# A change to a kernel

A Trainium2 kernel in raw Bass. Each change is traced through the code before it is run; then its result is given, and at the end why.

## The inputs

From the reference program:

~~~python
kernel_name = 'mk_sandwich_d1_jaxref_r8_2447eb'
_drawn_inputs = setup_inputs
def setup_inputs(seed: int=0):
    np.random.seed(seed)
    _w = jnp.asarray
    def _L0_attn_setup():
        import jax, jax.numpy as jnp
        import numpy as np
        EMBED_DIM = 256
        N_HEADS = 16
        HEAD_DIM = EMBED_DIM // N_HEADS
        B, T = (2, 256)
        def rope(x, pos):
            half = HEAD_DIM // 2
            freqs = 10000.0 ** (-jnp.arange(half, dtype=jnp.float32) / half)
            theta = pos[:, None].astype(jnp.float32) * freqs[None, :]
            sin = jnp.sin(theta)[None, None, :, :]
            cos = jnp.cos(theta)[None, None, :, :]
            x1 = x[..., 0::2]
            x2 = x[..., 1::2]
            return jnp.concatenate([x1 * cos - x2 * sin, x1 * sin + x2 * cos], axis=-1)
        key = jax.random.key(seed)
        k1, k2, k3, k4, k5 = jax.random.split(key, 5)
        bound_qkv = 1.0 / np.sqrt(EMBED_DIM)
        return {'x': jax.random.normal(k1, (B, T, EMBED_DIM), dtype=jnp.float32), 'w_qkv': jax.random.uniform(k2, (3 * EMBED_DIM, EMBED_DIM), minval=-bound_qkv, maxval=bound_qkv), 'b_qkv': jax.random.uniform(k3, (3 * EMBED_DIM,), minval=-bound_qkv, maxval=bound_qkv), 'w_out': jax.random.uniform(k4, (EMBED_DIM, EMBED_DIM), minval=-bound_qkv, maxval=bound_qkv), 'b_out': jax.random.uniform(k5, (EMBED_DIM,), minval=-bound_qkv, maxval=bound_qkv)}
    _L0_attn_in = _L0_attn_setup()
    def _L0_ffn_setup():
        import jax, jax.numpy as jnp
        import numpy as np
        B, S, D, H = (4, 256, 256, 1024)
        def fwht(x):
            orig_shape = x.shape
            n = orig_shape[-1]
            x = x.reshape(-1, n)
            h = 1
            while h < n:
                xb = x.reshape(-1, n // (2 * h), 2, h)
                a = xb[:, :, 0, :]
                b = xb[:, :, 1, :]
                x = jnp.stack([a + b, a - b], axis=2).reshape(-1, n)
                h *= 2
            scale = jnp.asarray(1.0 / np.sqrt(n), dtype=x.dtype)
            return (x * scale).reshape(orig_shape)
        key = jax.random.key(seed)
        kx, k1, k2, k3 = jax.random.split(key, 4)
        x = jax.random.normal(kx, (B, S, D), dtype=jnp.float32)
        W1 = jax.random.normal(k1, (H, D), dtype=jnp.float32) * (1.0 / np.sqrt(D))
        W2 = jax.random.normal(k2, (D, H), dtype=jnp.float32) * (1.0 / np.sqrt(H))
        W3 = jax.random.normal(k3, (H, D), dtype=jnp.float32) * (1.0 / np.sqrt(D))
        return {'x': x, 'W1': W1, 'W2': W2, 'W3': W3}
    _L0_ffn_in = _L0_ffn_setup()
    _d = {'L0_attn_x': _L0_attn_in['x'], 'L0_attn_w_qkv': _L0_attn_in['w_qkv'], 'L0_attn_b_qkv': _L0_attn_in['b_qkv'], 'L0_attn_w_out': _L0_attn_in['w_out'], 'L0_attn_b_out': _L0_attn_in['b_out'], 'L0_ffn_W1': _L0_ffn_in['W1'], 'L0_ffn_W2': _L0_ffn_in['W2'], 'L0_ffn_W3': _L0_ffn_in['W3']}
    _x0 = _d['L0_attn_x']
    _d['L0_attn_x'] = jax.random.normal(jax.random.fold_in(jax.random.key(seed), 1), (4, 512, 256), dtype=_x0.dtype)
    del _x0
    return _d
def setup_inputs(seed=0):
    import zlib
    import numpy as np
    out = dict(_drawn_inputs(seed))
    spreads = {}
    factors = {}
    for name, (base, spread) in spreads.items():
        noise = np.random.default_rng([zlib.crc32(name.encode()), seed]).standard_normal(out[name].shape)
        drawn = base * np.exp(spread * noise) if base else spread * noise
        out[name] = jnp.asarray(drawn.astype(out[name].dtype))
    for name, factor in factors.items():
        out[name] = (out[name] * factor).astype(out[name].dtype)
    return out
~~~

## The kernel

This version passes the check below. Parts that the changes do not touch are left out, as marked.

~~~python
from contextlib import ExitStack
import concourse.bass as bass
from concourse import mybir
F32 = mybir.dt.float32
F32R = mybir.dt.float32r
BF16 = mybir.dt.bfloat16
ALU = mybir.AluOpType
ACT = mybir.ActivationFunctionType
AX = mybir.AxisListType
BATCHES, TOKENS, DIM, HIDDEN, HEADS = 4, 512, 256, 1024, 16
HEAD = DIM // HEADS
P = 128
TILES = TOKENS // P
CH = DIM // P
HCH = HIDDEN // P
PAIRS = HEADS // 2
GROUPS = HEADS // 4
HALF = HEAD // 2
EPS = 1e-5
X_BANK = [0, 1, 2, 5]
H_BANK = [5, 3, 5, 3]
N_BANK = [5, 7, 5, 7]
Y_BANK = [6, 4]
# ... lines 24 to 48 stand in the diff
FIRST_MIX = "e0 c0 q0 e1 c1 q1 r0 q2 t0 r1 e2 c2 q3 t1 e3 c3 r2 t2 r3 t3".split()
MIX_LAST = """o0 o1 d0 d1 n0 n1 l0 l1 o2 d2 y0 s0 n2 o3 y1 l2 d3 s1 n3 y2 v0 l3 y3 s2 s3 v1 R0 R1 w0 R2 R3 w1 N0
    N1 N2 N3 H0 L0 H1 L1 H2 L2 H3 L3 u0 u1 u2 u3""".split()
def feed_forward_steps(units_after):
    steps, units = [], iter(range(N_UNITS if units_after else 0))
    early = 0
    def some(n):
        nonlocal early
        for _ in range(n):
            steps.append(("unit", next(units), 0))
            early += 1
# ... lines 60 to 72 left out
            steps.append(("gate", a, 0))
    rest = [("unit", n, 0) for n in units]
    z = [("z", 0, 0), ("z", 0, 1), ("ln_z", 0, 0), ("z", 0, 2), ("z", 0, 3), ("ln_z", 0, 1)]
# ... lines 76 to 90 stand in the diff
         "z0": range(2), "z1": range(2, 4)}
LN_STEPS = {n: 2 * len(r) + 1 for n, r in NORMS.items()}
def layer_kernel(nc, x, w_qkv, b_qkv, w_out, b_out, w1, w3, w2, rope, hadamard, eye, mask, selector, out):
    ctx = ExitStack()
    with ctx:
        def sb(name, shape, dt=F32):
            return ctx.enter_context(nc.sbuf_tensor(name, shape, dt))
        def sem(name):
            return ctx.enter_context(nc.semaphore(name))
        wqkv_s = sb("wqkv_s", [P, 2, CH, 3 * DIM], F32R)
        wo_s = sb("wo_s", [P, 2, CH, DIM], F32R)
        w1_s = sb("w1_s", [P, 2, CH, HIDDEN], F32R)
        w3_s = sb("w3_s", [P, 2, CH, HIDDEN], F32R)
        w2_s = sb("w2_s", [P, 2, HCH, DIM], F32R)
        bias_s = sb("bias_s", [P, 4 * DIM], F32R)
        sixty_fourth = sb("sixty_fourth", [P, P], F32R)
        rope_t = sb("rope_t", [P, TILES, 2, 2 * HALF])
        ident = sb("ident", [P, P])
# ... lines 109 to 116 stand in the diff
            sb(name, [P, words])
            def place(tensor, shape, dt=F32, word=0):
                words_used = 1
                for n in shape[1:]:
                    words_used *= n
                assert word + words_used // (2 if dt == BF16 else 1) <= words
                return nc.alloc_sbuf_tensor_at(tensor, shape, dt, offset=start + 4 * word)
            return place
        place = arena("attend_arena", PROBS * P_COLS)
        probs = place("probs", [P, PROBS, P_COLS])
        qk_s = place("qk_s", [P, 2, 4, TOKENS], F32R)
        qk_b = place("qk_b", [P, 2, 512], word=4096)
        rot = place("rot", [P, 2, 512], word=5120)
        rot_s = place("rot_s", [P, 512], word=6144)[:, :]
        gate = place("gate", [P, 2, TOKENS], word=6656)
        hid_s = place("hid_s", [P, 2, 2, TOKENS], F32R, word=7680)
        raw_bias = place("raw_bias", [P, 4 * DIM], word=9216)[:, :]
        bias_h = place("bias_h", [P, 4 * DIM], F32R, word=10240)[:, :]
        raw_wqkv = place("raw_wqkv", [P, CH * 3 * DIM], word=6656)[:, :]
        raw_wo = place("raw_wo", [P, CH * DIM], word=8192)[:, :]
# ... lines 137 to 144 stand in the diff
        o_t = sb("o_t", [P, GROUPS, TOKENS])
        xa = sb("xa", [P, TILES, DIM])
        xy = sb("xy", [P, 2, TILES, DIM])
# ... lines 148 to 155 stand in the diff
        minus_half = sb("minus_half", [P, TILES])
        spare = sb("spare", [P, 1])
        rstd = {n: sb("rstd_" + n, [P, TILES]) for n in ("x", "y", "h", "z")}
        shift = {n: sb("shift_" + n, [P, TILES]) for n in ("x", "y", "h", "z")}
        scratch = nc.dram_tensor("qk_scratch", [2, 2 * DIM, TOKENS], F32, kind="Internal").ap()
        q_words, k_words = q_t[:, :, :].bitcast(F32), k_t[:, :, :].bitcast(F32)
        ps = ctx.enter_context(nc.psum_tensor("ps", [P, 8, 512], F32))
        names = """x_in w_qkv_in eye_in selector_in bias_in const_in w2_in w_in xr_in
            scratch_in scratch_in_late qk_in qk_in_late out_sent
            split_h split_l w2_h w2_l made_sel zeroed eyes_made half_made mask_made bias_h bias_l had_made
            transformed transformed_h transformed_l ones_made
# ... lines 167 to 173 stand in the diff
        S = {n: sem("s_" + n) for n in names}
        block = ctx.enter_context(nc.Block())
        def bank(n, cols=512):
            return ps[:, n, 0:cols]
        def triple(eng, o, lhs, rhs, first, last, skip=False):
            for n, (i, j) in enumerate(((0, 0), (0, 1), (1, 0))):
                ins = eng.matmul(o, lhs(i), rhs(j), start=first and n == 0, stop=last and n == 2,
                                 skip_group_check=skip)
            return ins
        @block.sync
        def _(sp):
            def load_x(b):
                xv = x[bass.ds(b * TOKENS, TOKENS), :].rearrange("(t p) d -> p t d", p=P)
                sp.dma_start(xa[:, :, :], xv).then_inc(S["x_in"], 16)
            def load_xr(b):
                xv = x[bass.ds(b * TOKENS, TOKENS), :].rearrange("(t p) d -> p t d", p=P)
                sp.dma_start(xr, xv).then_inc(S["xr_in"], 16)
            def pack_qk(b, early_send):
                def halves(half):
                    return slice(half * TOKENS // 2, (half + 1) * TOKENS // 2)
                def send(half):
                    for s, done in ((0, "qk_h"), (1, "qk_l")):
                        sp.wait_ge(S[done], b * TILES + (half + 1) * TILES // 2)
                        sp.dma_start(scratch[s, :, halves(half)].rearrange("(c p) t -> p c t", p=P),
                                     qk_s[:, s, :, halves(half)].bitcast(F32))\
                          .then_inc(S["scratch_in" if half == 0 else "scratch_in_late"], 16)
# ... lines 200 to 220 stand in the diff
                else:
                    fetch_q(0)
# ... lines 223 to 225 left out
            def store(b):
                for half in range(2):
                    tiles = slice(2 * half, 2 * half + 2)
# ... lines 229 to 235 stand in the diff
            sp.dma_start(ident[:, :], eye).then_inc(S["eye_in"], 16)
            sp.dma_start(raw_bias[:, 0:3 * DIM], b_qkv.partition_broadcast(P)).then_inc(S["bias_in"], 16)
            sp.dma_start(raw_bias[:, 3 * DIM:], b_out.partition_broadcast(P)).then_inc(S["bias_in"], 16)
            sp.dma_start(had, hadamard).then_inc(S["const_in"], 16)
            sp.dma_start(raw_w2.rearrange("p (c n) -> p c n", c=HCH),
                         w2.rearrange("(c p) n -> p c n", p=P)).then_inc(S["w2_in"], 16)
            sp.dma_start(rope_t[:, :, :, :].rearrange("p t a b -> p t (a b)"),
                         rope.rearrange("(t p) a -> p t a", p=P)).then_inc(S["const_in"], 16)
            sp.dma_start(mask_f, mask).then_inc(S["const_in"], 16)
# ... lines 245 to 251 stand in the diff
            load_xr(0)
            pack_qk(1, EARLY_SEND[1])
            for b in range(1, BATCHES - 1):
                load_x(b + 1)
                store(b - 1)
                sp.wait_ge(S["out_sent"], b * 32)
# ... lines 258 to 260 left out
            sp.wait_ge(S["out_sent"], (BATCHES - 1) * 32)
            load_xr(BATCHES - 1)
            store(BATCHES - 1)
            sp.wait_ge(S["out_sent"], 32 * BATCHES)
        @block.tensor
        def _(pe):
            def turn_x(b, t):
                pe.wait_ge(S["norm_x"], b * TILES + t + 1)
                for c in range(CH):
                    ins = pe.transpose(ps[:, X_BANK[t], c * P:c * P + P], xa[:, t, c * P:c * P + P], ident[:, :])
                ins.then_inc(S["turned_x"], 1)
            def qkv(b, t):
# ... lines 273 to 284 left out
                for c in range(CH):
                    triple(pe, ps[:, 2, 0:DIM], lhs(c), lambda s: wqkv_s[:, s, c, 2 * DIM:3 * DIM], c == 0, False)
                pe.matmul(ps[:, 2, 0:DIM], sixty_fourth[:, :], bias_s[:, 2 * DIM:3 * DIM], start=False, stop=True)\
                  .then_inc(S["v_done"], 1)
            def turn_qk(b, t):
                pe.wait_ge(S["rotated"], b * TILES + t + 1)
                if t >= 1:
                    pe.wait_ge(S["qk_l"], b * TILES + t)
                for c in range(4):
# ... lines 294 to 334 stand in the diff
                    if g == 0:
                        pe.wait_ge(S["norm_z"], b * TILES + TILES)
                    pe.wait_ge(S["masked"], b * HEADS + 4 * g + 4)
                    if g >= 2:
                        pe.wait_ge(S["o_copied"], b * GROUPS + g - 1)
                for j in range(4):
                    h = 4 * g + j
                    ins = pe.matmul(ps[32 * j:32 * j + 32, 6 + g % 2, kt * P:TOKENS], v_t[:, kt, h, :],
                                    probs[:, h % PROBS, KEY_COL[kt]:KEY_COL[kt] + TOKENS - kt * P],
                                    start=(kt == 0), stop=(kt == TILES - 1), skip_group_check=True)
# ... lines 345 to 355 stand in the diff
                        pe.wait_ge(S["exp_done"], b * HEADS + HEADS)
                        for t in range(TILES):
# ... lines 358 to 360 left out
            def turn_o(b, t):
# ... lines 362 to 365 left out
                for g in range(GROUPS):
                    ins = pe.transpose(ps[:, 3 + t % 2, g * P:g * P + P], o_t[:, g, t * P:t * P + P], ident[:, :])
                ins.then_inc(S["turned_o"], 1)
            def turn_n(b, t):
# ... lines 370 to 372 left out
                for c in range(CH):
                    ins = pe.transpose(ps[:, N_BANK[t], c * P:c * P + P], y[:, t, c * P:c * P + P], ident[:, :])
                ins.then_inc(S["turned_n"], 1)
            def out_product(b, t):
# ... lines 377 to 383 left out
                pe.matmul(o, sixty_fourth[:, :], bias_s[:, 3 * DIM:4 * DIM], start=False, stop=t % 2 == 1,
                          skip_group_check=True).then_inc(S["y_done"], 1)
            def turn_h(b, t):
# ... lines 387 to 389 left out
                for c in range(CH):
                    ins = pe.transpose(ps[:, H_BANK[t], c * P:c * P + P], y[:, t, c * P:c * P + P], ident[:, :])
                ins.then_inc(S["turned_h"], 1)
# ... lines 393 to 409 left out
            def up(b, a, i):
                half, n = i // 2, i % 2
                if a == 0 and n == 0:
                    pe.wait_ge(S["xt2_l"], b * TILES + 2 * half + 2)
# ... lines 414 to 416 left out
                for k in range(CH):
                    ins = triple(pe, ps[:, 2 * (a % 2) + n, c], lambda s: w[:, s, k, a * P:a * P + P],
                                 lambda s: xt2[:, s, k, c], k == 0 and half == 0, k == CH - 1 and half == 1, skip=True)
                if i == 3:
                    ins.then_inc(S["up_done"], 1)
            def down(b, a, t):
                if t == 0:
                    pe.wait_ge(S["hid_l"], b * HCH + a + 1)
                ins = triple(pe, ps[:, 6 + t // 2, (t % 2) * DIM:(t % 2) * DIM + DIM],
                             lambda s: hid_s[:, a % 2, s, t * P:t * P + P], lambda s: w2_s[:, s, a, :],
                             a == 0 and t % 2 == 0, a == HCH - 1 and t % 2 == 1, skip=True)
                if a == HCH - 1 and t == TILES // 2 - 1:
                    ins.then_inc(S["down_half"], 1)
                if t == TILES - 1:
                    ins.then_inc(S["down_done"], 1)
# ... lines 432 to 439 left out
            def transform(c):
                for i in range(HCH):
                    sign = bin(i & c).count("1") % 2
                    for s in range(2):
                        ins = pe.matmul(ps[:, c // 2, (c % 2) * DIM:(c % 2) * DIM + DIM], had_s[:, sign, :],
                                        w2_s[:, s, i, :], start=(c % 2 == 0 and i == 0 and s == 0),
                                        stop=(c % 2 == 1 and i == HCH - 1 and s == 1), skip_group_check=True)
                ins.then_inc(S["transformed"], 1)
# ... lines 448 to 450 left out
            pe.wait_ge(S["split_l"], 1)
            pe.wait_ge(S["bias_h"], 2)
            pe.wait_ge(S["bias_l"], 1)
            mix(-1, FIRST_MIX)
            pe.wait_ge(S["had_made"], 2)
            pe.wait_ge(S["w2_l"], 1)
            pe.wait_ge(S["v_copied"], TILES)
            for c in range(HCH):
# ... lines 459 to 470 stand in the diff
            for b in range(BATCHES - 1):
                attend(b, True)
                mix(b, MIX)
# ... lines 474 to 478 left out
        def _(act):
            def high(b, t, turned, src, dst, done):
                act.wait_ge(S[turned], b * TILES + t + 1)
                act.activation(dst, src, ACT.Copy).then_inc(S[done], 1)
# ... lines 483 to 488 left out
            def copy_qkv(b, t):
# ... lines 490 to 493 left out
                act.activation(qk_b[:, t % 2, :], bank(t % 2), ACT.Copy).then_inc(S["qk_copied"], 1)
                act.wait_ge(S["v_done"], b * TILES + t + 1)
                act.activation(v_t[:, t, :, 0:HEAD], ps[:, 2, 0:DIM].rearrange("p (h d) -> p h d", h=HEADS), ACT.Copy)\
                   .then_inc(S["v_copied"], 1)
            def exps(b, h):
                if h >= PROBS:
                    act.wait_ge(S["pv_done"], b * GROUPS + (h - PROBS) // 4 + 1)
                act.wait_ge(S["st_done"], b * HEADS + h + 1)
                src = ps[:, 3 * (h % 2):3 * (h % 2) + 3, :].rearrange("p a n -> p (a n)")[:, 0:P_COLS]
# ... lines 503 to 508 left out
            def hid_high(b, a):
                act.wait_ge(S["hidden"], b * HCH + a + 1)
                if a >= 2:
# ... lines 512 to 529 stand in the diff
                    if m[0] == "q":
                        copy_qkv(b + 1, t)
                    elif m[0] == "r":
                        qk_high(b + 1, t)
                    elif m[0] == "n":
                        high(b, t, "turned_n", two(ps[:, N_BANK[t], 0:DIM]), xt2[:, 0, :, t * P:t * P + P], "on_h")
                    elif m == "N0":
                        act.activation(spare[:, :], minus_half[:, 0:1], ACT.Silu)
                    elif m[0] == "H":
                        high(b, t, "turned_h", two(ps[:, H_BANK[t], 0:DIM]), xt2[:, 0, :, t * P:t * P + P], "xt2_h")
                    elif m == "u3":
                        silu(b, 0)
            def feed_forward(b, steps):
                for kind, n, i in steps:
                    if kind == "up" and i == 3:
                        silu(b, n)
                    elif kind == "gate":
                        hid_high(b, n)
                        if n == HCH - 1:
                            act.activation(spare[:, :], minus_half[:, 0:1], ACT.Exp)
                    elif kind == "unit":
                        score_unit(b + 1, n, UNIT_BANKS)
# ... lines 552 to 562 stand in the diff
            act.activation(bias_h, raw_bias, ACT.Copy).then_inc(S["bias_h"], 1)
            act.activation(bias_s[0:P // 2, :], raw_bias[0:P // 2, :], ACT.Copy)
            act.wait_ge(S["eye_in"], 16)
            act.activation(sixty_fourth[:, :], ident[:, :], ACT.Identity, scale=0.0, bias=2.0 / P).then_inc(S["bias_h"], 1)
# ... lines 567 to 569 left out
            act.activation(w2_s[:, 0, :, :].rearrange("p c n -> p (c n)"), raw_w2, ACT.Copy).then_inc(S["w2_h"], 1)
            mix(-1, FIRST_MIX)
            act.wait_ge(S["w_in"], 48)
# ... lines 573 to 582 stand in the diff
                                   ps[:, 0:4, :].rearrange("p a n -> p (a n)"), ACT.Copy, scale=W2_SCALE)\
                       .then_inc(S["transformed_h"], 1)
            def iteration(b, order, steps):
                for h in range(HEADS):
                    exps(b, h)
                if order is MIX:
                    for t in range(TILES):
                        xt_high(b + 1, t)
                mix(b, order)
# ... lines 592 to 597 left out
        def _(pool):
            def root(b, which):
# ... lines 600 to 607 left out
                if which[0] == "z":
                    pool.wait_ge(S["ln_" + which], 2 * b + 1)
                    pool.tensor_tensor(s, s, shift["y"][:, tiles], ALU.add).then_inc(S["ln_" + which], 1)
            def rope_products(b, t):
# ... lines 612 to 617 left out
                for e in range(2):
                    ins = pool.tensor_tensor(o[:, :, e, :], src[:, :, 1 - e, :],
                                             tab[:, 1, e, :].unsqueeze(1).broadcast_to([P, 2 * HEADS, HALF]), ALU.mult)
                ins.then_inc(S["roped_s"], 1)
            def hid_low(b, a):
                pool.wait_ge(S["hid_h"], b * HCH + a + 1)
# ... lines 624 to 634 stand in the diff
                head = probs[:, h % PROBS, :]
                v = bass.AP(tensor=head.tensor, offset=head.offset, ap=[head.ap[0], [512, 3], [1, P]])
# ... lines 637 to 639 left out
                pool.affine_select(out=v, in_=v, compare_op=ALU.is_ge, fill=0.0, base=0,
                                   pattern=[[1, P]], channel_multiplier=-1).then_inc(S["masked"], 1)
            def iteration(b, order, steps):
                for h in range(HEADS):
# ... lines 644 to 649 stand in the diff
                    elif m[0] in "vw":
                        root(b, {"v": "y", "w": "h"}[m[0]] + m[1])
                for kind, n, i in steps:
                    if kind == "gate":
                        hid_low(b, n)
                    elif kind == "unit":
                        max_low(b + 1, n)
                    elif kind == "ln_z":
# ... lines 658 to 664 stand in the diff
                if m[0] == "e":
                    rope_products(0, int(m[1]))
            for n, (w, raw) in enumerate(((wo_s, raw_wo), (w3_s, raw_w3))):
                pool.wait_ge(S["split_h"], n + 3)
                pool.tensor_tensor(w[:, 1, :, :].rearrange("p c n -> p (c n)"), raw,
                                   w[:, 0, :, :].rearrange("p c n -> p (c n)").bitcast(F32), ALU.subtract)\
                    .then_inc(S["split_l"], 1)
            for n in range(N_UNITS):
                max_low(0, n)
            for b in range(BATCHES - 1):
                iteration(b, MIX, STEPS)
            iteration(BATCHES - 1, MIX_LAST, STEPS_LAST)
        @block.vector
        def _(dve):
            def tile_stats(which, t, src):
                dve.bn_stats(stats[which][:, t - NORMS[which][0], :], src).then_inc(S["var_" + which], 1)
            def variance(b, which):
                done, tiles, steps = S["var_" + which], len(NORMS[which]), LN_STEPS[which]
                for n in range(tiles):
                    dve.wait_ge(done, b * steps + n + 1)
                    dve.bn_aggr(mv[which][:, n, :], stats[which][:, n, :]).then_inc(done, 1)
                dve.wait_ge(done, b * steps + 2 * tiles)
                dve.tensor_scalar(mv[which][:, :, 1], mv[which][:, :, 1], EPS, None, ALU.add).then_inc(done, 1)
            def low(b, t, ready, src, h, dst, done):
                dve.wait_ge(S[ready], b * TILES + t + 1)
                dve.tensor_tensor(dst, src, h.bitcast(F32), ALU.subtract).then_inc(S[done], 1)
# ... lines 691 to 695 left out
            def qk_low(b, t):
                c = slice(t * P, t * P + P)
                low(b, t, "qk_h", two(ps[:, 7, :]), qk_s[:, 0, :, c], qk_s[:, 1, :, c], "qk_l")
            def rope_cos(b, t):
                dve.wait_ge(S["qk_copied"], b * TILES + t + 1)
                if t >= 2:
                    dve.wait_ge(S["turned_qk"], b * TILES + t - 1)
                dve.tensor_tensor(rot[:, t % 2, :].rearrange("p (h e) -> p h e", e=HEAD),
                                  qk_b[:, t % 2, :].rearrange("p (h e) -> p h e", e=HEAD),
                                  rope_t[:, t, 0, :].unsqueeze(1).broadcast_to([P, 2 * HEADS, HEAD]), ALU.mult)\
                   .then_inc(S["roped_c"], 1)
            def rotate(b, t):
                dve.wait_ge(S["roped_s"], b * TILES + t + 1)
# ... lines 709 to 727 stand in the diff
                dve.tensor_copy(o_t[:, g, :], bank(6 + g % 2)).then_inc(S["o_copied"], 1)
            def norm_x(b):
                dve.wait_ge(S["ln_x"], b + 1)
                for t in range(TILES):
                    dve.tensor_scalar(xa[:, t, :], xa[:, t, :], rstd["x"][:, t:t + 1], shift["x"][:, t:t + 1],
                                      ALU.mult, ALU.subtract).then_inc(S["norm_x"], 1)
            def sums(b, t):
# ... lines 735 to 737 left out
                src = ps[:, 3 + t % 2, :].rearrange("p (h d) -> p h d", h=HEADS)
                dve.reciprocal(recip[:, t % 2, :], src[:, :, HEAD]).then_inc(S["recips"], 1)
# ... lines 740 to 747 left out
            def mix(b, order):
                for m in order:
# ... lines 750 to 772 left out
                    elif m[0] == "R":
                        dve.wait_ge(S["ln_y%d" % (t // 2)], b + 1)
                        dve.scalar_tensor_tensor(out=xr[:, t, :], in0=projected(t), scalar=rstd["y"][:, t:t + 1],
                                                 in1=xr[:, t, :], op0=ALU.mult, op1=ALU.add).then_inc(S["resid"], 1)
# ... lines 777 to 779 left out
                    elif m[0] == "N":
                        dve.wait_ge(S["ln_h%d" % (t // 2)], b + 1)
                        dve.tensor_scalar(y[:, t, :], xr[:, t, :], rstd["h"][:, t:t + 1], shift["h"][:, t:t + 1],
                                          ALU.mult, ALU.subtract).then_inc(S["norm_h"], 1)
                    elif m[0] == "L":
                        low(b, t, "xt2_h", two(ps[:, H_BANK[t], 0:DIM]), xt2[:, 0, :, c], xt2[:, 1, :, c], "xt2_l")
            def feed_forward(b, steps):
                for kind, n, i in steps:
# ... lines 788 to 801 left out
                    elif kind == "norm_z":
                        dve.wait_ge(S["ln_z%d" % (i // 2)], 2 * b + 2)
                        dve.scalar_tensor_tensor(out=y[:, i, :], in0=ps[:, 6 + i // 2, (i % 2) * DIM:(i % 2) * DIM + DIM],
                                                 scalar=rstd["z"][:, i:i + 1], in1=xr[:, i, :],
                                                 op0=ALU.mult, op1=ALU.add).then_inc(S["norm_z"], 1)
# ... lines 807 to 815 left out
            def iteration(b, order, steps):
# ... lines 817 to 819 left out
                if order is MIX:
# ... lines 821 to 823 left out
                if order is MIX:
# ... lines 825 to 827 left out
                mix(b, order)
                feed_forward(b, steps)
            def split(w, raw, n):
                dve.wait_ge(S["split_h"], n)
# ... lines 832 to 838 stand in the diff
            norm_x(0)
            dve.wait_ge(S["bias_h"], 1)
            for t in range(TILES):
                xt_low(0, t)
            dve.tensor_tensor(bias_s[P // 2:P, :], raw_bias[P // 2:P, :], bias_h[P // 2:P, :].bitcast(F32), ALU.subtract)\
               .then_inc(S["bias_l"], 1)
            dve.wait_ge(S["const_in"], 48)
            dve.tensor_copy(had_s[:, 0, :], had).then_inc(S["had_made"], 1)
            dve.tensor_scalar(had_s[:, 1, :], had, -1.0, None, ALU.mult).then_inc(S["had_made"], 1)
            dve.wait_ge(S["w2_h"], 1)
            dve.tensor_tensor(w2_s[:, 1, :, :].rearrange("p c n -> p (c n)"), raw_w2,
                              w2_s[:, 0, :, :].rearrange("p c n -> p (c n)").bitcast(F32), ALU.subtract)\
               .then_inc(S["w2_l"], 1)
            mix(-1, FIRST_MIX)
            dve.tensor_copy(ident_r[:, :], ident[:, :]).then_inc(S["eyes_made"], 1)
            dve.memset(mask_row[:, 0:TOKENS - P], 0.0).then_inc(S["mask_made"], 1)
            dve.tensor_copy(mask_row[:, TOKENS - P:], mask_f).then_inc(S["mask_made"], 1)
            dve.wait_ge(S["mask_made"], 2)
            split(w1_s, raw_w1, 2)
            for n in range(N_UNITS):
                score_unit(0, n, FIRST_UNIT_BANKS)
                if n == FIRST_W2_PARTS[1]:
                    dve.wait_ge(S["transformed_h"], 1)
                    dve.scalar_tensor_tensor(out=w2_s[:, 1, :, :].rearrange("p c n -> p (c n)"),
                                             in0=ps[:, 0:4, :].rearrange("p a n -> p (a n)"), scalar=W2_SCALE,
                                             in1=w2_s[:, 0, :, :].rearrange("p c n -> p (c n)").bitcast(F32),
                                             op0=ALU.mult, op1=ALU.subtract).then_inc(S["transformed_l"], 1)
# ... lines 866 to 868 left out
def kernel(**inputs):
# ... lines 870 to 874 left out
    order = np.arange(3 * DIM).reshape(3, HEADS, HALF, 2)
    order = np.concatenate([order[:2].transpose(0, 1, 3, 2).reshape(-1), order[2].reshape(-1)])
# ... lines 877 to 882 left out
    sel = np.zeros((2, HEADS, HEADS), np.float32)
# ... lines 884 to 905 left out
~~~

## The check

Each version is built for the chip and then run in the instruction-level simulator with its race detector on. The run must end, and the outputs must be finite and agree with the reference within bounds. A version can fail by a data race, a semaphore race, a deadlock, NaN or inf, wrong values, a read of memory that it has not written, or a refusal by the build. The simulator fills memory that was never written with NaN and refuses most reads of bytes that still belong to an earlier tile.

## Change 1, to the kernel above

~~~diff
--- before.py
+++ after.py
@@ -24,25 +24,28 @@
 PV_LAG = 6
 SCALE = HEAD ** -0.5
 W2_SCALE = HIDDEN ** -0.5
-QK_ROWS = 3 * 2 * HEAD
-MAX_ROWS = 2 * HEADS
+BLOCK = 4 * HEAD
+MAX_AT = 2 * HEAD
+Q_SLOTS = ((0, 0), (1, 0), (3, 1))
+K_SLOTS = ((0, 0), (1, 1), (3, 0))
+FETCHED = 16 * 2 * (len(Q_SLOTS) + len(K_SLOTS))
 KEY_COL = [0, 512, 1024, 896]
 P_COLS = 1280
 UNITS = []
 for _qt in range(TILES):
     _n = TILES // (_qt + 1)
-    UNITS += [("scores", _qt, list(range(h, h + _n))) for h in range(0, HEADS, _n)]
+    UNITS += [("scores", _qt, list(range(a, a + _n))) for a in range(0, PAIRS, _n)]
 N_SCORES = len(UNITS)
 for _qt in range(TILES):
     _last = max(i for i, u in enumerate(UNITS) if u[0] == "scores" and u[1] == _qt)
-    UNITS.insert(min(_last + 5, len(UNITS)), ("turn", _qt, []))
+    UNITS.insert(min(_last + 3, len(UNITS)), ("turn", _qt, []))
 N_UNITS = len(UNITS)
 SCORE_NO = [sum(u[0] == "scores" for u in UNITS[:n]) for n in range(N_UNITS)]
 def unit_banks(early):
-    banks = [4 + n % 2 for n in range(min(early, N_UNITS))]
-    order = [0, 1, 2, 3, 4, 5]
-    banks += [order[n % 6] for n in range(N_UNITS - len(banks))]
-    return banks[:-1] + [5]
+    banks = [4 for n in range(min(early, N_UNITS))]
+    order = [0, 2, 4]
+    banks += [order[n % 3] for n in range(N_UNITS - len(banks))]
+    return banks[:-1] + [4]
 MIX = """o0 o1 d0 d1 n0 n1 q0 l0 l1 e0 c0 o2 d2 y0 o3 s0 n2 y1 l2 d3 s1 n3 y2 v0 l3 q1 r0 y3 s2 s3 e1 c1 t0
     v1 e2 c2 q2 R0 r1 R1 w0 R2 R3 t1 q3 w1 r2 e3 c3 N0 N1 N2 t2 r3 N3 t3 H0 L0 H1 L1 H2 L2 H3 L3 u0 u1
     u2 u3""".split()
@@ -76,15 +79,14 @@
     for half in range(2):
         z += [(kind, 0, 2 * half + t) for kind in ("norm_z", "final") for t in range(2)]
     return steps + rest + z, early
-UNITS_AFTER = [(0, 0, 0), (3, 2, 0), (1, 3, 0), (4, 1, 0), (4, 0, 0), (4, 5, 0), (5, 6, 0), (4, 2, 0), (0, 0, 3)]
+UNITS_AFTER = [(0, 0, 0), (2, 1, 0), (2, 1, 0), (2, 1, 0), (2, 1, 0), (2, 1, 0), (2, 2, 0), (2, 2, 0), (0, 0, 1)]
 STEPS, EARLY_UNITS = feed_forward_steps(UNITS_AFTER)
 STEPS_LAST, _ = feed_forward_steps(None)
 UNIT_BANKS = unit_banks(EARLY_UNITS)
-FIRST_UNIT_BANKS = [4 + n % 4 for n in range(N_UNITS - 1)] + [5]
+FIRST_UNIT_BANKS = [4 + 2 * (n % 2) for n in range(N_UNITS - 1)] + [4]
 PROBS = 10
-FIRST_SELECTOR = [None, 0, 2, 9]
-FIRST_TRANSFORM = [-1, -1, -1, -1, -1, 4, 8, 13]
-FIRST_W2_PARTS = [14, 19]
+FIRST_TRANSFORM = [-1, -1, -1, -1, -1, 2, 4, 7]
+FIRST_W2_PARTS = [8, 11]
 ROOT_AFTER = 5
 EARLY_SEND = (False, False)
 NORMS = {"x": range(4), "y0": range(2), "y1": range(2, 4), "h0": range(2), "h1": range(2, 4),
@@ -109,8 +111,10 @@
         ident_r = sb("ident_r", [P, P], F32R)
         mask_row = sb("mask_row", [P, TOKENS], BF16)
         q_t = sb("q_t", [P, PAIRS, TOKENS], F32R)
-        k_t = sb("k_t", [P, HEADS, TOKENS], F32R)
-        xt = q_t[:, 0:4, :].rearrange("p (s c) t -> p s c t", s=2)
+        k_t = sb("k_t", [P, PAIRS, TOKENS], F32R)
+        xt = sb("xt", [P, 2, CH, TOKENS], F32R)
+        sel = sb("sel", [P, PAIRS])
+        masked_scores = sb("masked_scores", [P, 2, 2, TOKENS], BF16)
         v_t = sb("v_t", [P, TILES, HEADS, 2 * HEAD])
         def arena(name, words):
             start = nc.sbuf_base
@@ -137,8 +141,6 @@
         had = place("had", [P, P], word=11264)[:, :]
         had_s = place("had_s", [P, 2, P], F32R, word=11264 + P)
         mask_f = place("mask_f", [P, P], word=11264 + 3 * P)[:, :]
-        sel = place("sel", [P, HEADS], word=11264 + 4 * P)[:, :]
-        masked_scores = place("masked_scores", [P, 2, TOKENS], BF16, word=11264 + 4 * P + HEADS)
         place = arena("turned_arena", 2 * CH * TOKENS)
         xt2 = place("xt2", [P, 2, CH, TOKENS], F32R)
         raw_w1 = place("raw_w1", [P, CH * HIDDEN])[:, :]
@@ -148,8 +150,8 @@
         xr, y = xy[:, 0, :, :], xy[:, 1, :, :]
         raw_w2 = o_t[:, :, :].rearrange("p a b -> p (a b)")
         raw_w3 = xy[:, :, :, :].rearrange("p a b c -> p (a b c)")
-        maxima = sb("maxima", [P, 2, HEADS])
-        max_s = sb("max_s", [P, 2, 2, HEADS], F32R)
+        maxima = sb("maxima", [P, 2, 2, PAIRS])
+        max_s = sb("max_s", [P, 2, 2, MAX_AT], F32R)
         recip = sb("recip", [P, 2, HEADS])
         stats = {n: sb("stats_" + n, [P, len(r), 6]) for n, r in NORMS.items()}
         mv = {n: sb("mv_" + n, [P, len(r), 2]) for n, r in NORMS.items()}
@@ -167,7 +169,7 @@
             var_x var_y0 var_y1 var_h0 var_h1 var_z0 var_z1 ln_x ln_y0 ln_y1 ln_h0 ln_h1 ln_z0 ln_z1
             root_x root_y0 root_y1 root_h0 root_h1 root_z0 root_z1
             norm_x turned_x xt_h xt_l qk_done v_done qk_copied v_copied roped_c roped_s rotated
-            turned_qk qk_h qk_l cutting scored maxed max_h max_l max_turned rows_in
+            turned_qk qk_h qk_l cutting scored maxed max_h max_l max_turned rows_even rows_odd rows_zeroed
             st_done exp_done masked pv_done o_copied
             turned_o recips normed turned_n on_h on_l y_done resid norm_h turned_h xt2_h xt2_l
             up_done silu_done hidden hid_h hid_l down_half down_done norm_z final""".split()
@@ -200,21 +202,22 @@
                 def fetch_k(half):
                     c = halves(half)
                     sp.wait_ge(S["scratch_in" if half == 0 else "scratch_in_late"], b * 32 + 32)
-                    for j, ks in enumerate((0, 1, 0)):
+                    for slot, ks in K_SLOTS:
                         kp = scratch[ks, DIM:2 * DIM, c].rearrange("(a e p) t -> e p a t", e=2, p=HEAD)
                         for e in range(2):
-                            dst = k_words[32 * j + HEAD * e:32 * j + HEAD * e + HEAD, :, c]
-                            sp.dma_start(dst.rearrange("p (a e) t -> p e a t", e=2)[:, e, :, :], kp[e])\
+                            row = BLOCK * e + HEAD * slot
+                            sp.dma_start(k_words[row:row + HEAD, :, c], kp[e])\
                               .then_inc(S["qk_in" if half == 0 else "qk_in_late"], 16)
                 def fetch_q(half):
                     c = halves(half)
-                    for j, qs in enumerate((0, 0, 1)):
-                        sp.dma_start(q_words[32 * j:32 * j + 32, :, c],
-                                     scratch[qs, 0:DIM, c].rearrange("(a p) t -> p a t", p=32))\
-                          .then_inc(S["qk_in" if half == 0 else "qk_in_late"], 16)
+                    for slot, qs in Q_SLOTS:
+                        qp = scratch[qs, 0:DIM, c].rearrange("(a e p) t -> e p a t", e=2, p=HEAD)
+                        for e in range(2):
+                            row = BLOCK * e + HEAD * slot
+                            sp.dma_start(q_words[row:row + HEAD, :, c], qp[e])\
+                              .then_inc(S["qk_in" if half == 0 else "qk_in_late"], 16)
                 send(0)
                 fetch_k(0)
-                sp.wait_ge(S["v_done"], b * TILES + TILES)
                 if early_send:
                     send(1)
                     fetch_q(0)
@@ -229,7 +232,11 @@
                     sp.wait_ge(S["final"], b * TILES + 2 * half + 2)
                     ov = out[bass.ds(b * TOKENS + half * (TOKENS // 2), TOKENS // 2), :].rearrange("(t p) d -> p t d", p=P)
                     sp.dma_start(ov, y[:, tiles, :]).then_inc(S["out_sent"], 16)
-            sp.dma_start(sel[QK_ROWS:P, :], selector).then_inc(S["selector_in"], 16)
+            for e in range(2):
+                for half in range(2):
+                    row = BLOCK * e + MAX_AT + PAIRS * half
+                    sp.dma_start(sel[row:row + PAIRS, :], selector[HEADS * half:HEADS * half + PAIRS, 0:PAIRS])\
+                      .then_inc(S["selector_in"], 16)
             load_x(0)
             sp.dma_start(raw_wqkv.rearrange("p (c n) -> p c n", c=CH),
                          w_qkv.rearrange("(c p) n -> p c n", p=P)).then_inc(S["w_qkv_in"], 16)
@@ -245,7 +252,6 @@
             for w, raw in ((w_out, raw_wo), (w1, raw_w1), (w3, raw_w3)):
                 sp.dma_start(raw.rearrange("p (c n) -> p c n", c=CH), w.rearrange("(c p) n -> p c n", p=P))\
                   .then_inc(S["w_in"], 16)
-            sp.wait_ge(S["zeroed"], 2)
             pack_qk(0, EARLY_SEND[0])
             load_x(1)
             sp.wait_ge(S["split_l"], 4)
@@ -294,41 +300,46 @@
                     ins = pe.transpose(ps[:, 7, c * P:c * P + P], rot[:, t % 2, c * P:c * P + P], ident[:, :])
                 ins.then_inc(S["turned_qk"], 1)
             def score_unit(b, n, banks):
-                kind, qt, heads = UNITS[n]
+                kind, qt, pairs = UNITS[n]
                 before = [i for i in range(n) if banks[i] == banks[n]]
                 if n == 0:
-                    pe.wait_ge(S["qk_in"], (b + 1) * 144)
+                    pe.wait_ge(S["qk_in"], (b + 1) * FETCHED)
+                    if b:
+                        pe.wait_ge(S["rows_zeroed"], 2 * b)
                     pe.wait_ge(S["qk_l"], b * TILES + TILES)
-                if kind == "scores" and qt == TILES // 2 and heads[0] == 0:
-                    pe.wait_ge(S["qk_in_late"], (b + 1) * 144)
+                if kind == "scores" and qt == TILES // 2 and pairs[0] == 0:
+                    pe.wait_ge(S["qk_in_late"], (b + 1) * FETCHED)
                 if before:
                     if UNITS[before[-1]][0] == "turn":
-                        pe.wait_ge(S["rows_in"], 2 * (b * TILES + UNITS[before[-1]][1] + 1))
+                        pe.wait_ge(S["rows_even"], 2 * (b * TILES + UNITS[before[-1]][1] + 1))
+                        pe.wait_ge(S["rows_odd"], 2 * (b * TILES + UNITS[before[-1]][1] + 1))
                     else:
                         pe.wait_ge(S["maxed"], b * N_SCORES + SCORE_NO[before[-1]] + 1)
                 else:
                     if banks[n] < 4:
                         pe.wait_ge(S["hidden"], b * HCH)
-                o = ps[:, banks[n], :]
                 if kind == "turn":
                     pe.wait_ge(S["max_l"], b * TILES + qt + 1)
-                    pe.transpose(o[0:MAX_ROWS, 0:P].bitcast(F32R), max_s[:, qt % 2, :, :].rearrange("p s h -> p (s h)"),
+                    pe.transpose(ps[0:BLOCK, banks[n], 0:P].bitcast(F32R), max_s[:, qt % 2, :, :].rearrange("p e r -> p (e r)"),
                                  ident_r[:, :]).then_inc(S["max_turned"], 1)
                     return
                 keys = (qt + 1) * P
-                for i, h in enumerate(heads):
-                    ins = pe.matmul(o[:, i * keys:(i + 1) * keys], q_t[0:QK_ROWS, h // 2, qt * P:qt * P + P],
-                                    k_t[0:QK_ROWS, h, 0:keys], start=(i == 0), stop=(i == len(heads) - 1),
-                                    skip_group_check=True)
+                for i, a in enumerate(pairs):
+                    for e in range(2):
+                        rows = slice(BLOCK * e, BLOCK * e + BLOCK)
+                        ins = pe.matmul(ps[:, banks[n] + e, i * keys:(i + 1) * keys], q_t[rows, a, qt * P:qt * P + P],
+                                        k_t[rows, a, 0:keys], start=(i == 0), stop=(i == len(pairs) - 1),
+                                        skip_group_check=True)
                 ins.then_inc(S["scored"], 1)
             def score_t(b, h):
+                rows = slice(BLOCK * (h % 2), BLOCK * (h % 2) + BLOCK)
                 if h >= 2:
                     pe.wait_ge(S["exp_done"], b * HEADS + h - 1)
                 for kt in range(TILES):
                     col = 3 * (h % 2) * 512 + KEY_COL[kt]
                     n = TOKENS - kt * P
-                    ins = pe.matmul(ps[:, col // 512, col % 512:col % 512 + n], k_t[:, h, kt * P:kt * P + P],
-                                    q_t[:, h // 2, kt * P:TOKENS], start=(kt != 3), stop=(kt != 1), skip_group_check=True)
+                    ins = pe.matmul(ps[:, col // 512, col % 512:col % 512 + n], k_t[rows, h // 2, kt * P:kt * P + P],
+                                    q_t[rows, h // 2, kt * P:TOKENS], start=(kt != 3), stop=(kt != 1), skip_group_check=True)
                 ins.then_inc(S["st_done"], 1)
             def values(b, g, kt):
                 if kt == 0:
@@ -345,11 +356,10 @@
                 if kt == TILES - 1:
                     ins.then_inc(S["pv_done"], 1)
             def attend(b, ahead):
-                pe.wait_ge(S["rows_in"], 2 * (b + 1) * TILES - 1)
                 pe.wait_ge(S["maxed"], (b + 1) * N_SCORES)
                 for h in range(HEADS + PV_LAG):
-                    if h == 1:
-                        pe.wait_ge(S["rows_in"], 2 * (b + 1) * TILES)
+                    if h < 4:
+                        pe.wait_ge(S["rows_odd" if h % 2 else "rows_even"], 2 * (b + 1) * TILES - 1 + h // 2)
                     if h < HEADS:
                         score_t(b, h)
                     if h == HEADS + 1 and ahead:
@@ -459,12 +469,13 @@
                 if FIRST_TRANSFORM[c] < 0:
                     transform(c)
             pe.wait_ge(S["eyes_made"], 1)
+            pe.wait_ge(S["zeroed"], 3)
+            pe.wait_ge(S["made_sel"], 4)
             for n in range(N_UNITS):
                 score_unit(0, n, FIRST_UNIT_BANKS)
                 for c in range(HCH):
                     if FIRST_TRANSFORM[c] == n:
                         transform(c)
-            pe.wait_ge(S["made_sel"], 4)
             pe.wait_ge(S["ones_made"], 1)
             pe.wait_ge(S["split_l"], 4)
             pe.wait_ge(S["transformed_l"], 1)
@@ -512,18 +523,21 @@
                     act.wait_ge(S["down_done"], b * HCH + a - 1)
                 act.activation(hid_s[:, a % 2, 0, :], gate[:, a % 2, :], ACT.Copy).then_inc(S["hid_h"], 1)
             def score_unit(b, n, banks):
-                kind, qt, heads = UNITS[n]
+                kind, qt, pairs = UNITS[n]
                 if kind == "turn":
                     act.wait_ge(S["max_turned"], b * TILES + qt + 1)
-                    for first, pairs in ((0, 1), (1, PAIRS - 1)):
-                        act.activation(q_t[QK_ROWS:P, first:first + pairs, qt * P:qt * P + P],
-                                       ps[0:MAX_ROWS, banks[n], 0:P].unsqueeze(1).broadcast_to([MAX_ROWS, pairs, P]),
-                                       ACT.Copy).then_inc(S["rows_in"], 1)
-                elif heads[-1] == HEADS - 1:
+                    for first, count in ((0, 1), (1, PAIRS - 1)):
+                        for e, done in ((0, "rows_even"), (1, "rows_odd")):
+                            if e == 0 or qt < TILES - 1:
+                                row = BLOCK * e + MAX_AT
+                                act.activation(q_t[row:row + 2 * PAIRS, first:first + count, qt * P:qt * P + P],
+                                               ps[MAX_AT * e:MAX_AT * e + 2 * PAIRS, banks[n], 0:P].unsqueeze(1)
+                                               .broadcast_to([2 * PAIRS, count, P]), ACT.Copy).then_inc(S[done], 1)
+                elif pairs[-1] == PAIRS - 1:
                     act.wait_ge(S["maxed"], b * N_SCORES + SCORE_NO[n] + 1)
                     if qt >= 2:
                         act.wait_ge(S["max_turned"], b * TILES + qt - 1)
-                    act.activation(max_s[:, qt % 2, 0, :], maxima[:, qt % 2, :], ACT.Copy).then_inc(S["max_h"], 1)
+                    act.activation(max_s[:, qt % 2, :, 0:PAIRS], maxima[:, qt % 2, :, :], ACT.Copy).then_inc(S["max_h"], 1)
             def mix(b, order):
                 for m in order:
                     t = int(m[1]) if m[1:].isdigit() else 0
@@ -552,11 +566,13 @@
             def split(w, raw):
                 act.activation(w[:, 0, :, :].rearrange("p c n -> p (c n)"), raw, ACT.Copy).then_inc(S["split_h"], 1)
             def select(n):
-                h = slice(4 * n, 4 * n + 4)
-                act.activation(k_t[QK_ROWS:P, h, :], sel[QK_ROWS:P, h].unsqueeze(2).broadcast_to([MAX_ROWS, 4, TOKENS]),
+                rows = slice(BLOCK * (n % 2) + MAX_AT, BLOCK * (n % 2) + MAX_AT + 2 * PAIRS)
+                a = slice(4 * (n // 2), 4 * (n // 2) + 4)
+                act.activation(k_t[rows, a, :], sel[rows, a].unsqueeze(2).broadcast_to([2 * PAIRS, 4, TOKENS]),
                                ACT.Copy).then_inc(S["made_sel"], 1)
-            act.wait_ge(S["selector_in"], 16)
+            act.wait_ge(S["selector_in"], 64)
             select(0)
+            select(1)
             act.wait_ge(S["w_qkv_in"], 16)
             split(wqkv_s, raw_wqkv)
             act.wait_ge(S["bias_in"], 32)
@@ -573,10 +589,10 @@
             split(w1_s, raw_w1)
             split(wo_s, raw_wo)
             split(w3_s, raw_w3)
+            select(2)
+            select(3)
             for n in range(N_UNITS):
                 score_unit(0, n, FIRST_UNIT_BANKS)
-                if n in FIRST_SELECTOR:
-                    select(FIRST_SELECTOR.index(n))
                 if n == FIRST_W2_PARTS[0]:
                     act.wait_ge(S["transformed"], HCH)
                     act.activation(w2_s[:, 0, :, :].rearrange("p c n -> p (c n)"),
@@ -624,11 +640,16 @@
                 pool.tensor_tensor(hid_s[:, a % 2, 1, :], gate[:, a % 2, :], hid_s[:, a % 2, 0, :].bitcast(F32),
                                    ALU.subtract).then_inc(S["hid_l"], 1)
             def max_low(b, n):
-                kind, qt, heads = UNITS[n]
-                if kind == "scores" and heads[-1] == HEADS - 1:
+                kind, qt, pairs = UNITS[n]
+                if kind == "scores" and pairs[-1] == PAIRS - 1:
                     pool.wait_ge(S["max_h"], b * TILES + qt + 1)
-                    pool.tensor_tensor(max_s[:, qt % 2, 1, :], maxima[:, qt % 2, :], max_s[:, qt % 2, 0, :].bitcast(F32),
-                                       ALU.subtract).then_inc(S["max_l"], 1)
+                    pool.tensor_tensor(max_s[:, qt % 2, :, PAIRS:2 * PAIRS], maxima[:, qt % 2, :, :],
+                                       max_s[:, qt % 2, :, 0:PAIRS].bitcast(F32), ALU.subtract).then_inc(S["max_l"], 1)
+            def zero_rows(b):
+                pool.wait_ge(S["st_done"], (b + 1) * HEADS)
+                for e in range(2):
+                    row = BLOCK * e + MAX_AT
+                    pool.memset(q_t[row:row + 2 * PAIRS, :, :].bitcast(F32), 0.0).then_inc(S["rows_zeroed"], 1)
             def cut(b, h):
                 pool.wait_ge(S["exp_done"], b * HEADS + h + 1)
                 pool.sem_inc(S["cutting"], 1)
@@ -644,6 +665,8 @@
                     cut(b, h)
                     if h == ROOT_AFTER and order is MIX:
                         root(b + 1, "x")
+                if order is MIX:
+                    zero_rows(b)
                 for m in order:
                     if m[0] == "e":
                         rope_products(b + 1, int(m[1]))
@@ -658,7 +681,9 @@
                         root(b, "z%d" % i)
             pool.memset(minus_half[:, :], -0.5).then_inc(S["half_made"], 1)
             pool.wait_ge(S["half_made"], 1)
-            pool.memset(k_t[0:QK_ROWS, 0:HEADS // 2, :].bitcast(F32), 0.0).then_inc(S["zeroed"], 1)
+            pool.memset(max_s[:, :, :, :].bitcast(F32), 0.0).then_inc(S["zeroed"], 1)
+            pool.wait_ge(S["zeroed"], 1)
+            pool.memset(q_t[MAX_AT:MAX_AT + 2 * PAIRS, :, :].bitcast(F32), 0.0).then_inc(S["zeroed"], 1)
             root(0, "x")
             pool.wait_ge(S["const_in"], 48)
             for m in FIRST_MIX:
@@ -709,19 +734,28 @@
                 dve.wait_ge(S["roped_c"], b * TILES + t + 1)
                 dve.tensor_tensor(rot[:, t % 2, :], rot[:, t % 2, :], rot_s, ALU.add).then_inc(S["rotated"], 1)
             def score_unit(b, n, banks):
-                kind, qt, heads = UNITS[n]
+                kind, qt, pairs = UNITS[n]
                 if kind == "turn":
+                    if qt == TILES - 1:
+                        dve.wait_ge(S["max_turned"], b * TILES + qt + 1)
+                        row = BLOCK + MAX_AT
+                        for first, count in ((0, 1), (1, PAIRS - 1)):
+                            dve.tensor_copy(q_t[row:row + 2 * PAIRS, first:first + count, qt * P:qt * P + P],
+                                            ps[MAX_AT:MAX_AT + 2 * PAIRS, banks[n], 0:P].unsqueeze(1)
+                                            .broadcast_to([2 * PAIRS, count, P])).then_inc(S["rows_odd"], 1)
                     return
                 dve.wait_ge(S["scored"], b * N_SCORES + SCORE_NO[n] + 1)
-                if qt >= 2 and heads[0] == 0:
+                if qt >= 2 and pairs[0] == 0:
                     dve.wait_ge(S["max_l"], b * TILES + qt - 1)
                 keys = (qt + 1) * P
                 if SCORE_NO[n] >= 2:
                     dve.wait_ge(S["maxed"], b * N_SCORES + SCORE_NO[n] - 1)
-                for i, h in enumerate(heads):
-                    ins = dve.tensor_tensor_reduce(masked_scores[:, SCORE_NO[n] % 2, i * keys:(i + 1) * keys], ps[:, banks[n], i * keys:(i + 1) * keys],
-                                                   mask_row[:, TOKENS - keys:], 1.0, -3e38, ALU.add, ALU.max,
-                                                   maxima[:, qt % 2, h:h + 1])
+                for e in range(2):
+                    for i, a in enumerate(pairs):
+                        c = slice(i * keys, (i + 1) * keys)
+                        ins = dve.tensor_tensor_reduce(masked_scores[:, SCORE_NO[n] % 2, e, c], ps[:, banks[n] + e, c],
+                                                       mask_row[:, TOKENS - keys:], 1.0, -3e38, ALU.add, ALU.max,
+                                                       maxima[:, qt % 2, e, a:a + 1])
                 ins.then_inc(S["maxed"], 1)
             def copy_o(b, g):
                 dve.wait_ge(S["pv_done"], b * GROUPS + g + 1)
@@ -832,7 +866,7 @@
                 dve.tensor_tensor(w[:, 1, :, :].rearrange("p c n -> p (c n)"), raw,
                                   w[:, 0, :, :].rearrange("p c n -> p (c n)").bitcast(F32), ALU.subtract)\
                    .then_inc(S["split_l"], 1)
-            dve.memset(k_t[0:QK_ROWS, HEADS // 2:HEADS, :].bitcast(F32), 0.0).then_inc(S["zeroed"], 1)
+            dve.memset(q_t[BLOCK + MAX_AT:BLOCK + MAX_AT + 2 * PAIRS, :, :].bitcast(F32), 0.0).then_inc(S["zeroed"], 1)
             dve.memset(v_t[:, :, :, HEAD:2 * HEAD], 1.0).then_inc(S["ones_made"], 1)
             layer_x(0)
             split(wqkv_s, raw_wqkv, 1)
~~~

### Trace

1. Hunks in order.
 - Constants: `BLOCK` 64, `MAX_AT` 32, slot tables, `FETCHED` 192. Units now hold pairs; unit banks become 4, or the cycle 0/2/4, with the last unit on bank 4.
 - `FIRST_UNIT_BANKS` alternates 4/6 and ends on 4. Transform and w2 positions move.
 - `k_t` shrinks to 8 pairs. `xt`, `sel` and `masked_scores` get their own space. `maxima` and `max_s` are reshaped.
 - `rows_in` is split into `rows_even`/`rows_odd`, and `rows_zeroed` is new.
 - Sync: `fetch_k`, `fetch_q` and selector loads change; the waits on `v_done` and `zeroed` go.
 - Tensor: `score_unit`, `score_t`, the waits in `attend`, and the start-up waits.
 - Scalar: row copies, `max_s` high part, `select`.
 - Pool: `max_low`, `zero_rows`, two memsets and a wait on `zeroed`.
 - Vector: the last odd row copy, paired maxima, and a memset of `q_t` rows 96 to 111.

2. Do the fetch counts agree? `fetch_k` issues 3 slots x 2 parities = 6 DMAs and `fetch_q` another 6, so each half adds 12 x 16 = 192 = `FETCHED`. Slots 0, 1, 3 give q hi, hi, lo against k hi, lo, hi, which are the three wanted products. Rows are 0-31 and 48-63 for e=0, and 64-95 and 112-127 for e=1. The gaps 32-47 and 96-111 hold the maxima rows. The counts close.

3. Who writes the gap rows before the first score matmul, which now reads all 64 rows? For `k_t`, `select(0)` to `select(3)` cover both parities and pairs 0-3 and 4-7, and PE waits for `made_sel` 4. For `q_t`, Pool zeroes rows 32-47, Vector zeroes rows 96-111, and PE waits for `zeroed` 3. `max_s` columns 16-31 of each parity come from Pool's first memset. These closed waits require every increment, so they are met only when all three memsets are finished.

4. Removed waits. `v_done` in `pack_qk` protected `xt` while it lay in `q_t`; `xt` is now a separate tensor. For a later batch, `send` waits for `qk_h`, which follows transposes PE runs after `attend(b)`. MATMULs complete in program order by the Trainium skill (TensorE), so the old readers of `q_t` and `k_t` are done. The old wait for `zeroed` 2 covered `k_t` data rows that DMAs overwrote; those rows are no longer zeroed. Both removals close.

5. `zero_rows(b)` waits for `st_done` (b+1)*16, the last reader of batch b's rows, and adds 2. PE at n=0 of batch b waits for `rows_zeroed` 2*b: 2, 4, 6. Scores of qt read columns qt before that qt's turn writes them, because the turn waits for `max_l`, which follows every unit of qt. This closes.

6. Units: 2 + 4 + 8 + 8 = 22 scores. Turns land at 4, 9, 18 and 25, so `N_UNITS` is 26. In the first pass n=18 is on bank 4, and n=20 on bank 4 waits for `rows_even` and `rows_odd` 6. The turn at 25 comes later, so Vector's two `rows_odd` increments for qt=3 follow Scalar's six. In the later pass a turn at 18 is also followed by a unit on its bank before 25. The mixed producers of `rows_odd` are therefore ordered.

7. Row tiles: e=0 runs rows 0-63 into an even bank and e=1 rows 64-127 into the next, so two row tiles never share a bank at once. In `score_t`, even heads use banks 0-2 and odd heads banks 3-5. For the last turn Scalar reads PSUM partitions 0-15 and Vector 32-47 of bank 4, different quadrants, which the Trainium skill (PSUM) permits. Start partitions 0, 32, 64 and 96 cause no suspicion.

8. Semaphore `zeroed`. Pool runs `pool.memset(max_s[:, :, :, :].bitcast(F32), 0.0).then_inc(S["zeroed"], 1)`, then `pool.wait_ge(S["zeroed"], 1)`, then the `q_t` memset with a second increment. Vector runs `dve.memset(q_t[BLOCK + MAX_AT:...]...).then_inc(S["zeroed"], 1)` before its first printed wait. Can anything order Vector's increment after Pool's wait? Pool waits only for its own `half_made`, and Vector waits for nothing there. No edge exists in either direction. The value 1 can thus mean "`max_s` cleared" or "Vector's rows cleared".

9. Does something make that harmless to a semaphore check? The next Pool memset touches `q_t`, not `max_s`, so the data do not depend on it, and PE's wait for 3 is exact. Yet the wait itself is satisfiable by either engine's increment. In the earlier code the only wait on `zeroed` was for 2, the sum of both increments. `split_l` is also shared, but PE's wait for 1 there precedes Pool's increments: Pool needs `split_h` 3, which Scalar gives after `FIRST_MIX` work that itself needs PE past that wait. So `zeroed` 1 is a new kind of wait: two unordered producers and an intermediate count.

10. `attend` waits. Each batch gives 8 to `rows_even` and 8 to `rows_odd`. The code waits for `2 * (b + 1) * TILES - 1 + h // 2`: for b=0, h=0 needs even 7, h=1 odd 7, h=2 even 8, h=3 odd 8. For the data rows this fits: pair 0 first, the others later.

11. Does it also protect the PSUM source? The last turn is on bank 4. `score_t(0,1)` writes columns 1536, 2048, 2560 and 2432, and column 2048 is bank 4 columns 0-383. At `rows_odd` 7 Vector's second copy, pairs 1-7 from bank 4 columns 0-127, can still be reading. Scalar's second even copy is likewise known complete only at h=2. The wait on `exp_done` in `score_t` starts at h=2. The old code waited for the full count at h=1. This is a PE write against Vector and Scalar reads of one bank and quadrant with no order: a real data race, reached at the first `attend`.

12. Remaining places. `masked_scores` has two slots by score number with the `maxed` lag of two. `max_s` high is rewritten after `max_turned` of qt-2. `hidden` guards banks 0-3 in the later pass. The contents of `sel` in `kernel` lie in omitted lines; the 8x8 corners are taken from each half. No further fault appears.

13. Ranking. Two faults stand on every schedule. The `zeroed` wait is among Pool's first instructions, before any matmul; the bank 4 race comes only at head 1 of the first attention. The forecast is a failure, reported first as a semaphore race on `zeroed`; if that wait is tolerated, the data race on bank 4 follows.

Verdict before the run: it fails with a semaphore race (chance of passing: 4 in 100).

### Result

The version failed with a semaphore race.

~~~text
SemaphoreRace: Pool (I-4037) waits for semaphore $119 s_zeroed >= 1, which can be met by DVE (I-4594) (incremented it to 1) and also by Pool (I-4035) (incremented it to 2): on hardware the wait may pass after either.
~~~

## Trying a fix

Step 8: Pool's I-4037 wait for s_zeroed >= 1 is met by DVE I-4594 or Pool I-4035. It orders only disjoint memsets of `max_s` and `q_t`; PE's count of 3 covers both, so the wait can go. Step 11's early bank 4 overwrite is mended by full row counts.

~~~diff
--- before.py
+++ after.py
@@ -359,6 +359,8 @@
                 pe.wait_ge(S["maxed"], (b + 1) * N_SCORES)
                 for h in range(HEADS + PV_LAG):
-                    if h < 4:
-                        pe.wait_ge(S["rows_odd" if h % 2 else "rows_even"], 2 * (b + 1) * TILES - 1 + h // 2)
+                    if h < 2:
+                        pe.wait_ge(S["rows_even"], 2 * (b + 1) * TILES - 1 + h)
+                    if h == 1:
+                        pe.wait_ge(S["rows_odd"], 2 * (b + 1) * TILES)
                     if h < HEADS:
                         score_t(b, h)
@@ -683,5 +685,4 @@
             pool.wait_ge(S["half_made"], 1)
             pool.memset(max_s[:, :, :, :].bitcast(F32), 0.0).then_inc(S["zeroed"], 1)
-            pool.wait_ge(S["zeroed"], 1)
             pool.memset(q_t[MAX_AT:MAX_AT + 2 * PAIRS, :, :].bitcast(F32), 0.0).then_inc(S["zeroed"], 1)
             root(0, "x")
~~~

Only PE's wait for 3 on `zeroed` remains, and it counts all three memsets. Later writes of `max_s` follow PE's scores. At h=1 both row counts are 8, 16, 24 or 32, so Scalar and Vector have left bank 4 before it is overwritten. No space changes and no cyclic wait appears. The risk is a further fault in a changed part or against an omitted line, hidden by the early stop. Chance of passing: 76 in 100.

The patched version failed with a data race.

~~~text
RaceCondition: Serialization hazard (Pool instruction with Q7 core 2 writing SBUF partitions 32-47 then Pool instruction with Q7 core 0 writing SBUF partitions 32-47): the earlier instruction is Pool instruction #6 and engine Pool is only synchronized with Pool instructions through #5 when the current instruction issues; two Q7 cores both reading, or both writing, the same 16 SBUF partitions at the same time can corrupt data and hang the Pool engine (seen on trn2 hardware). Make the Pool engine wait for the earlier instruction's completion before it issues the current one.
Earlier instruction:
I-4031 :  PL Memset wait:S[s_half_made]>=1 out=[dt.float32@max_s_set:[[128, 128], [1, 128]]] mode=Const constant=0  update:S[s_zeroed]++1
Current instruction:
I-4032 :  PL Memset out=[dt.float32@q_t_set+131072:[[4096, 16], [1, 4096]]] mode=Const constant=0  update:S[s_zeroed]++1
~~~

### A second try, on top of the first

The first patch fell short: the semaphore race is gone, but its cause wrongly called the deleted wait needless because the tensors are disjoint. It kept Pool's cores apart. I-4031 clears `max_s` on 128 partitions, where core 2 serves 32-47. I-4032 starts at partition 32 of `q_t`, where core 0 serves 32-47. Change 1 brought in these offset Pool memsets. Pool needs a completion wait on a count that Vector cannot meet, so Vector's memset gets its own semaphore. The same slip stands at three more places: `root(0, "x")` follows the start-up `q_t` memset, `zero_rows` follows the last `affine_select` with only `st_done` awaited, and full-width Pool work follows `zero_rows`. Waits on `zeroed` 2, `masked` and `rows_zeroed` close them.

~~~diff
--- before.py
+++ after.py
@@ -170,5 +170,5 @@
             root_x root_y0 root_y1 root_h0 root_h1 root_z0 root_z1
             norm_x turned_x xt_h xt_l qk_done v_done qk_copied v_copied roped_c roped_s rotated
-            turned_qk qk_h qk_l cutting scored maxed max_h max_l max_turned rows_even rows_odd rows_zeroed
+            turned_qk qk_h qk_l cutting scored maxed max_h max_l max_turned rows_even rows_odd rows_zeroed odd_zeroed
             st_done exp_done masked pv_done o_copied
             turned_o recips normed turned_n on_h on_l y_done resid norm_h turned_h xt2_h xt2_l
@@ -472,5 +472,6 @@
                     transform(c)
             pe.wait_ge(S["eyes_made"], 1)
-            pe.wait_ge(S["zeroed"], 3)
+            pe.wait_ge(S["zeroed"], 2)
+            pe.wait_ge(S["odd_zeroed"], 1)
             pe.wait_ge(S["made_sel"], 4)
             for n in range(N_UNITS):
@@ -650,7 +651,9 @@
             def zero_rows(b):
                 pool.wait_ge(S["st_done"], (b + 1) * HEADS)
+                pool.wait_ge(S["masked"], (b + 1) * HEADS)
                 for e in range(2):
                     row = BLOCK * e + MAX_AT
                     pool.memset(q_t[row:row + 2 * PAIRS, :, :].bitcast(F32), 0.0).then_inc(S["rows_zeroed"], 1)
+                pool.wait_ge(S["rows_zeroed"], 2 * (b + 1))
             def cut(b, h):
                 pool.wait_ge(S["exp_done"], b * HEADS + h + 1)
@@ -685,5 +688,7 @@
             pool.wait_ge(S["half_made"], 1)
             pool.memset(max_s[:, :, :, :].bitcast(F32), 0.0).then_inc(S["zeroed"], 1)
+            pool.wait_ge(S["zeroed"], 1)
             pool.memset(q_t[MAX_AT:MAX_AT + 2 * PAIRS, :, :].bitcast(F32), 0.0).then_inc(S["zeroed"], 1)
+            pool.wait_ge(S["zeroed"], 2)
             root(0, "x")
             pool.wait_ge(S["const_in"], 48)
@@ -868,5 +873,5 @@
                                   w[:, 0, :, :].rearrange("p c n -> p (c n)").bitcast(F32), ALU.subtract)\
                    .then_inc(S["split_l"], 1)
-            dve.memset(q_t[BLOCK + MAX_AT:BLOCK + MAX_AT + 2 * PAIRS, :, :].bitcast(F32), 0.0).then_inc(S["zeroed"], 1)
+            dve.memset(q_t[BLOCK + MAX_AT:BLOCK + MAX_AT + 2 * PAIRS, :, :].bitcast(F32), 0.0).then_inc(S["odd_zeroed"], 1)
             dve.memset(v_t[:, :, :, HEAD:2 * HEAD], 1.0).then_inc(S["ones_made"], 1)
             layer_x(0)
~~~

Only Pool now raises `zeroed`, so counts 1 and 2 each name one memset, and PE still waits for all three through two semaphores. `masked` reaches 16 per batch and `rows_zeroed` 2, matching the new Pool waits, whose producers all precede them, so no cycle arises. One semaphore is added. The two memsets inside `zero_rows` both use core 0 but on different partitions. A further fault hidden so far remains the main risk. Chance of passing: 79 in 100.

The patched version passed the check.

The run confirms that both the ambiguous wait and the reported core overlap are gone (it was not run on a chip). The patch cures both faults and keeps the change's layout. It gives up overlap between Pool's cores around the `q_t` memsets. The waits in and after `zero_rows`, the one before `root(0, "x")`, and the fuller row counts at h=1 rest on the code, since no run tested them alone. What `root(0, "x")` issues stands in left-out lines, so the need for the wait before it cannot be read in full from the printed code.

## Why change 1 failed

Two rules decide the case. By the first message, a wait must not be satisfiable by either of two unordered increments. Before the change the only wait on `zeroed` was for the sum of both producers.

By the second message, two Q7 cores must not both read or both write the same 16 SBUF partitions at once. The Trainium skill (GPSIMD Engine Reference) adds that consecutive Pool instructions are no barrier between cores. Earlier, Pool's `k_t` memset began at partition 0, so each core served the same partitions as in full-width work.

The intermediate wait was therefore needed, though its two tensors are disjoint. On a chip, Vector's increment could let it pass while `max_s` is still being cleared, and the two cores could then meet, which the message says can corrupt data and hang Pool. PE's count of 3 orders the score units after the memsets but not the memsets among themselves.

The trace in hindsight. The forecast was right. Step 8 holds and decided it by finding no edge between Vector's increment and Pool's wait for 1. Step 9 is right that the wait for 3 is exact, but it judged the early wait by data alone: what it protects is the order of Pool's cores, as the first try's run showed when the wait was deleted.

The last sentence of step 7 found nothing suspicious in the start partitions 0, 32, 64 and 96. For a Pool instruction the start partition decides which core serves which partitions, so it had to be counted. Step 12's "No further fault appears" likewise missed Pool's memsets next to full-width Pool work: the one at start-up begins at partition 32, and the two in `zero_rows` begin at 32 and 96. Step 5 weighed `zero_rows` against PE's reads and the turn's writes only.

Step 11 named another fault that no result reports. At h=1 the failing version waits for `rows_odd` 7 of 8, while `score_t` writes bank 4 from column 2048. The patched version waits there for `rows_even` and `rows_odd` at `2 * (b + 1) * TILES`. No run shows that race alone. Step 12 left the contents of `sel` to omitted lines; the passing run gives no sign of a fault there.

To carry over. When a change adds an intermediate wait on a semaphore that another engine also increments, list every increment that could supply that count and look for an edge ordering them. An exact final count elsewhere does not make the intermediate wait unambiguous. Before calling such a wait on Pool needless, count the cores from each instruction's start partition: disjoint tensors can still put two cores on the same partitions. Count them too wherever a change places a Pool instruction with another start partition beside existing Pool work.
